# A change to a kernel

A Trainium2 kernel in raw Bass for eight cores. Each change is traced through the code before it is run; then its result is given, and at the end why.

## The inputs

From the reference program:

~~~python
kernel_name = 'mk_prb_d1_jaxref_1024_55f674'
~~~

The reference program's inputs, by name, type and shape, before any split over the cores:

~~~text
L0_attn_inputs: float32 [4, 8192, 1024]
L0_attn_W1: float32 [1024, 2048]
L0_attn_b1: float32 [2048]
L0_attn_W2: float32 [1024, 1024]
L0_attn_b2: float32 [1024]
L0_attn_conv_shared_weight: float32 [16, 15]
L0_ffn_w1: float32 [4096, 1024]
L0_ffn_conv_w: float32 [4096, 1, 3]
L0_ffn_conv_b: float32 [4096]
L0_ffn_w2: float32 [1024, 4096]
~~~

## The kernel

This version passes the check below. Parts that the changes do not touch are left out, as marked.

~~~python
import numpy as np
import ml_dtypes
from contextlib import ExitStack
import concourse.bass as bass
import concourse.mybir as mybir
from concourse.bass_utils import run_bass_kernel_spmd
F32 = mybir.dt.float32
BF16 = mybir.dt.bfloat16
FP8 = mybir.dt.float8e4
I32 = mybir.dt.int32
Alu = mybir.AluOpType
Act = mybir.ActivationFunctionType
AX = mybir.AxisListType
D = 1024
E2 = 2048
HID = 4096
KC = 8
NH = 16
NK = 15
CORE_T = 4096
PADL = 128
HALO = 128
IN_T = PADL + CORE_T + HALO
NT = 33
NO = 32
NX = 4
TW = 142
MAGIC = 12582912.0
RSQ = 1597463007.0
WIN = 256
NW = 16
HC = 32
STEPS = NW * HC
FW = 8 + WIN + 8
LAG = 14
C_MX, C_S2 = 6, 8
RND0 = 12
NU = 64
RING = 8
KEPT = 16
SUM_AT = 18
QU_FROM = 19
MU_ORDER = list(range(KEPT, NU)) + [0] + list(range(1, KEPT))
QU_LOADS = [0] + list(range(KEPT, NU))
N_LOADS = NU + len(QU_LOADS)
def load_unit(n):
    return MU_ORDER[n] if n < NU else QU_LOADS[n - NU]
def load_slot(n):
    if n < NU:
        u = MU_ORDER[n]
        if 1 <= u < KEPT:
            return u - 8 if u >= 12 else 8 + u
        return n % RING
    r = n - NU
    return r % 4 if r >= 33 else r % RING
def load_count(n):
    return sum(load_slot(m) == load_slot(n) for m in range(n + 1))
def qu_load(u):
    return MU_ORDER.index(u) if 1 <= u < KEPT else NU + QU_LOADS.index(u)
def loads_after(u):
    n0 = qu_load(u)
    later = [n for n in range(n0 + 1, N_LOADS) if load_slot(n) == load_slot(n0)]
    return later[:1]
def bg_units(p):
    if 3 <= p < SUM_AT - 1:
        i = sum(mu_step(t) for t in range(3, p))
        return [("mu", u) for u in range(i, min(NU, i + mu_step(p)))]
    if QU_FROM <= p < NT:
        i = QU_STEP * (p - QU_FROM)
        return [("qu", u) for u in range(i, i + QU_STEP)]
    return []
def mu_step(p):
    return {3: 1, 4: 3}.get(p, 5)
QU_STEP = 4
LEFT = list(range(QU_STEP * (NT - QU_FROM), NU))
def build_nc():
    nc = bass.Bass("TRN2", target_bir_lowering=False)
    ap = lambda name, shape, dt, kind: nc.dram_tensor(name, shape, dt, kind=kind).ap()
    x_h = ap("xin", [IN_T, D], F32, "ExternalInput")
    W1_h = ap("W1", [D, E2], F32, "ExternalInput")
    b1_h = ap("b1r", [128, 16], F32, "ExternalInput")
    W2_h = ap("W2", [D, D], F32, "ExternalInput")
    b2b_h = ap("b2b", [128, D], F32, "ExternalInput")
    csw_h = ap("cswr", [128, NH * NK], F32, "ExternalInput")
    w1T_h = ap("fw1t", [D, HID], F32, "ExternalInput")
# ... lines 86 to 92 left out
    scr_T = ap("scr_T", [NH, 143 * 128], BF16, "Internal")
    scr_b = ap("scr_b", [3, E2], BF16, "Internal")
    ctx = ExitStack()
    ps = lambda name, shape, dt: ctx.enter_context(nc.psum_tensor(name, shape, dt))
    sem = lambda name: ctx.enter_context(nc.semaphore(name))
    sbk = lambda c, name, shape, dt=F32: c.enter_context(nc.sbuf_tensor(name, shape, dt))
# ... lines 99 to 111 left out
    ca = ExitStack()
    sa = lambda name, shape, dt=F32: sbk(ca, name, shape, dt)
    W1s = sa("W1s", [128, KC * E2], BF16)
    xn = sa("xn", [128, D])
    xnT = sa("xnT", [128, 2 * D], BF16)
    xnb = sa("xnb", [128, D], BF16)
    nbf = sa("nbf", [128, D], BF16)
    nT = sa("nT", [128, 2 * D], BF16)
    sg = sa("sg", [128, 2 * 512])
    stg = sa("stg", [128, 4 * D])
    W2s = sa("W2s", [128, KC * D], BF16)
    convT = sa("convT", [128, KC * WIN], BF16)
    xglu = sa("xglu", [128, 5 * D], BF16)
    Tz = sa("Tz", [128, NH * TW], BF16)
    b2b = sa("b2b_c", [128, D])
    xr = sa("xr", [128, NX * D])
    rt = sa("rt", [128, 2 * D])
    brow = sa("brow", [128, 512], BF16)
    lnc = sa("lnc", [128, 2 * 24])
    ca.close()
    cf = ExitStack()
    sf = lambda name, shape, dt=F32: sbk(cf, name, shape, dt)
    tapA = sf("tapA", [128, 3 * WIN])
    y4 = sf("y4", [128, 2 * 4 * WIN])
    ab4 = sf("ab4", [128, 2 * 4 * WIN])
    mx = sf("mx", [128, 4 * WIN])
    mf = sf("mf", [128, WIN])
    srow = sf("srow", [128, WIN])
# ... lines 140 to 153 left out
    q2f = q2[:].bitcast(F32)
    land = [q1f[:, i * D:(i + 1) * D] for i in range(8)] + [q2f[:, i * D:(i + 1) * D] for i in range(8)]
    fex = rt[:, 0:240]
    fmx = rt[:, 240:256]
# ... lines 158 to 171 left out
    d_cw = sem("d_cw_consts")
    d_z = sem("d_zeros")
    d_t1 = sem("d_filter_stored")
    d_t2 = sem("d_toeplitz")
    d_w1 = [[sem(f"d_W1_{s}_{i}") for i in range(KC)] for s in range(2)]
    d_w2 = [sem(f"d_W2_{i}") for i in range(KC)]
    d_x = [sem(f"d_x{i}") for i in range(NX)]
    d_r = [sem("d_r0"), sem("d_r1")]
    d_n = [sem("d_n0"), sem("d_n1")]
    d_bg = [sem(f"d_stage{i}") for i in range(8 + 12)]
    d_nw = [sem("d_win0"), sem("d_win1")]
    d_rl = [sem("d_resid0"), sem("d_resid1")]
    d_xa = [sem("d_x_added0"), sem("d_x_added1")]
    d_o = [sem("d_out0"), sem("d_out1")]
    p_set = sem("p_memsets")
    p_rs = sem("p_rstd")
    p_ch = sem("p_chain")
    p_q = sem("p_h_scaled")
    a_exp = sem("a_exp")
    a_w1 = sem("a_W1_cast")
    a_w2 = sem("a_W2_cast")
    a_xb = sem("a_xn_bf16")
    a_xT = sem("a_xnT")
    a_sg = [sem("a_gate0"), sem("a_gate1")]
    a_cT = sem("a_convT")
    a_abs = sem("a_abs_sum")
    a_t = sem("a_w_scaled")
    a_q = sem("a_w_ternary")
    a_A = sem("a_tap_mid")
    a_h = sem("a_silu")
    a_ab = sem("a_abs_h")
    a_s2 = sem("a_s2b")
    v_ch = sem("v_chain")
    v_fs = sem("v_filter_shifted")
    v_f = sem("v_filter")
    v_bp = sem("v_b1_parts")
    v_id = sem("v_identity_f32")
    v_w1 = sem("v_W1_cast")
    v_bn = sem("v_stats")
    v_xn = sem("v_xn")
    v_n = sem("v_n_bf16")
    v_nT = sem("v_nT")
    v_gl = [sem("v_glu0"), sem("v_glu1")]
    v_r = sem("v_attn")
    v_cl = sem("v_w_clipped")
    v_sp = sem("v_scale_split")
    v_qs = sem("v_scales")
    v_B = sem("v_tap_left")
    v_Y = sem("v_taps")
# ... lines 221 to 235 left out
    def slot_buf(i):
        if i < 4:
            return stg[:, i * D:(i + 1) * D]
        return land[i + 8] if i < 8 else land[i - 8]
    xs = lambda p: xr[:, (p % NX) * D:(p % NX + 1) * D]
    xv = lambda t: t.rearrange("p (k c) -> p k c", k=KC)
    def xnT_of(p):
        return xT2 if p == 2 else xnT[:, (p % 2) * D:(p % 2 + 1) * D]
    def w1_banks(p, s):
        return (bk[2 * p], bk[2 * p + 1]) if p < 3 else (bk[2 * s], bk[2 * s + 1])
    def conv_use(p, u):
        return 4 * ((p - 3) // 2) + u + 1
    def is_conv(p):
        return p % 2 == 1 and 3 <= p <= 33
    def is_w2(p):
        return p % 2 == 0 and 4 <= p <= 34
    def sp_n(e, p):
        e.wait_ge(v_nT, p + 1)
        e.dma_start(out=scr_n[p + 1], in_=nT[:, (p % 2) * D:(p % 2 + 1) * D]).then_inc(d_n[p % 2], 16)
    def sp_r(e, t):
        e.wait_ge(v_r, 2 * t + 2)
        e.dma_start(out=scr_r[t * 128:(t + 1) * 128, :], in_=rt[:, (t % 2) * D:(t % 2 + 1) * D]).then_inc(d_r[t % 2], 16)
    def sp_x(e, p):
        if p >= NX:
            e.wait_ge(v_xn, p - NX + 1)
        e.dma_start(out=xs(p), in_=x_h[PADL + 128 * p:PADL + 128 * (p + 1), :]).then_inc(d_x[p % NX], 16)
    def w1_load(e, s, kc):
        e.dma_start(out=land[s * KC + kc].rearrange("p (h c) -> p h c", h=2),
                    in_=W1_h[kc * 128:(kc + 1) * 128, :].rearrange("p (h c) -> p h c", h=2)[:, :, s * 512:(s + 1) * 512]
                    ).then_inc(d_w1[s][kc], 16)
    def sp_win(e, w):
        if w >= 2:
            e.wait_ge(t_f1, HC * (w - 1))
        nw = nTw[:, (w % 2) * KC * FW:(w % 2 + 1) * KC * FW].rearrange("p (k c) -> p k c", k=KC)
        for i in range(2):
            e.dma_start(out=nw[:, :, 8 + 128 * i:136 + 128 * i], in_=xv(scr_n[2 * w + 1 + i])).then_inc(d_nw[w % 2], 16)
        e.dma_start(out=nw[:, :, 0:8], in_=xv(scr_n[2 * w])[:, :, 120:128]).then_inc(d_nw[w % 2], 16)
        e.dma_start(out=nw[:, :, 264:272], in_=xv(scr_n[2 * w + 3])[:, :, 0:8]).then_inc(d_nw[w % 2], 16)
    def sp_resid(e, t):
        if t >= 2:
            e.wait_ge(d_o[t % 2], 16 * (t // 2))
        o = (t % 2) * D
        e.dma_start(out=ro[:, o:o + D], in_=scr_r[t * 128:(t + 1) * 128, :]).then_inc(d_rl[t % 2], 16)
    def sp_out(e, t):
        e.wait_ge(v_o, 2 * t + 2)
        e.dma_start(out=out_h[t * 128:(t + 1) * 128, :], in_=ro[:, (t % 2) * D:(t % 2 + 1) * D]).then_inc(d_o[t % 2], 16)
    def w2_load(e, kc):
        if kc % 2 == 0:
            e.wait_ge(v_w1, kc // 2 + 1)
        else:
            e.wait_ge(a_w1, kc // 2 + 1)
        e.dma_start(out=land[kc], in_=W2_h[kc * 128:(kc + 1) * 128, :]).then_inc(d_w2[kc], 16)
    def sp(e):
        sp_x(e, 0)
        w1_load(e, 0, 0)
        sp_x(e, 1)
        w1_load(e, 0, 2)
        w1_load(e, 0, 4)
        sp_x(e, 2)
        w1_load(e, 0, 6)
        for kc in range(KC):
            w1_load(e, 1, kc)
        sp_x(e, 3)
        e.wait_ge(p_set, 4)
        e.dma_start(out=scr_n[0], in_=zrow).then_inc(d_z, 16)
        sp_n(e, 0)
        e.wait_ge(v_f, 1)
        e.dma_start(out=scr_T.rearrange("h (t c) -> t h c", c=143),
                    in_=Zs.rearrange("p (h c) -> p h c", h=NH)).then_inc(d_t1, 16)
        sp_x(e, 4)
        sp_n(e, 1)
        for kc in range(4):
            w2_load(e, kc)
        e.wait_ge(d_t1, 16)
        e.dma_start(out=Tz[:].rearrange("p (h c) -> p h c", h=NH),
                    in_=scr_T[:, 0:TW * 128].rearrange("h (t c) -> t h c", c=TW)).then_inc(d_t2, 16)
        sp_x(e, 5)
        for kc in range(4, KC):
            w2_load(e, kc)
        sp_n(e, 2)
        sp_x(e, 6)
        sp_n(e, 3)
        sp_x(e, 7)
        for p in range(3, 33):
            if is_w2(p - 1):
                sp_r(e, p - 4)
            if p + 5 < NT:
                sp_x(e, p + 5)
            if p + 1 < NT:
                sp_n(e, p + 1)
            if is_w2(p):
                sp_r(e, p - 4)
        e.wait_ge(d_n[0], 16 * 17)
        e.wait_ge(d_n[1], 16 * 16)
        sp_win(e, 0)
        sp_win(e, 1)
        sp_r(e, 29)
        sp_r(e, 30)
        sp_r(e, 31)
        e.wait_ge(d_r[0], 16 * 16)
        e.wait_ge(d_r[1], 16 * 16)
        sp_resid(e, 0)
        sp_resid(e, 1)
        for t in range(NO):
            if t % 2 == 0 and t // 2 + 2 < NW:
                sp_win(e, t // 2 + 2)
            sp_out(e, t)
            if t + 2 < NO:
                sp_resid(e, t + 2)
        e.wait_ge(d_o[0], 16 * 16)
        e.wait_ge(d_o[1], 16 * 16)
    def pool_rstd(e, p):
        c = (p % 2) * 24
        v, y, t = lnc[:, c + 14:c + 15], lnc[:, c + 15:c + 16], lnc[:, c + 16:c + 17]
        yi = y.bitcast(I32)
        e.wait_ge(v_bn, p + 1)
        base = 10 * p
        e.tensor_scalar(yi, v.bitcast(I32), -0.5, RSQ, Alu.mult, Alu.add).then_inc(p_ch, 1)
        for it in range(3):
            e.wait_ge(p_ch, base + 3 * it + 1)
            e.tensor_scalar(t, y, y, v, Alu.mult, Alu.mult).then_inc(p_ch, 1)
            e.wait_ge(p_ch, base + 3 * it + 2)
            e.tensor_scalar(t, t, -0.5, 1.5, Alu.mult, Alu.add).then_inc(p_ch, 1)
            e.wait_ge(p_ch, base + 3 * it + 3)
            e.tensor_tensor(y, y, t, Alu.mult).then_inc(p_ch, 1)
        e.wait_ge(p_ch, base + 10)
        e.nop().then_inc(p_rs, 1)
    def pool_xr(e, t):
        e.wait_ge(d_rl[t % 2], 16 * (t // 2 + 1))
        o = (t % 2) * D
        e.dma_start(out=ro[:, o:o + D], in_=x_h[PADL + t * 128:PADL + (t + 1) * 128, :],
                    accum_op=Alu.add).then_inc(d_xa[t % 2], 16)
    def pool(e):
        e.memset(onesb[:], 1.0).then_inc(p_set, 1)
        e.memset(brow[:], 0.0).then_inc(p_set, 1)
        e.memset(Zs, 0.0).then_inc(p_set, 1)
        e.memset(zrow, 0.0).then_inc(p_set, 1)
        pool_rstd(e, 0)
        e.wait_ge(v_bp, 1)
        e.dma_start(out=scr_b.rearrange("i (p c) -> p i c", p=128),
                    in_=b1p.rearrange("p (i c) -> p i c", i=3)).then_inc(d_bs, 16)
        pool_rstd(e, 1)
        e.wait_ge(d_bs, 16)
        e.wait_ge(p_set, 2)
        for i in range(3):
            e.dma_start(out=brow[i:128:32, :], in_=scr_b[i].rearrange("(q c) -> q c", q=4)).then_inc(d_br, 16)
        pool_rstd(e, 2)
        e.dma_start(out=b2b[:], in_=b2b_h[:]).then_inc(d_cw, 16)
        e.dma_start(out=cwc[:], in_=cw_h[:]).then_inc(d_cw, 16)
        e.dma_start(out=cbc[:], in_=cb_h[:]).then_inc(d_cw, 16)
        for p in range(3, NT):
            pool_rstd(e, p)
        e.wait_ge(v_r, 64)
        e.wait_ge(d_r[0], 16 * 16)
        e.wait_ge(d_r[1], 16 * 16)
        for w in range(NW):
            e.wait_ge(a_s2, w + 1)
            for c in range(8):
                ch8 = 8 * w + c
                t, hq = c // 4, c % 4
                if ch8 >= 2:
                    e.wait_ge(v_q, ch8 - 1)
# ... lines 398 to 404 left out
    def pe_tx(e, p):
        e.wait_ge(a_xb, p + 1)
        if p == 1:
            e.wait_ge(a_xT, 1)
        elif p:
            e.wait_ge(v_nT, p)
        for kc in range(KC):
            i = e.transpose(bT[:, kc * 128:(kc + 1) * 128], xnb[:, kc * 128:(kc + 1) * 128], idb[:])
        i.then_inc(t_x, 1)
    def pe_tn(e, p):
        e.wait_ge(v_n, p + 1)
        e.wait_ge(a_xT, max(p + 1, 2))
        if p == 1:
            e.wait_ge(v_nT, 1)
        for kc in range(KC):
            i = e.transpose(bT[:, kc * 128:(kc + 1) * 128], nbf[:, kc * 128:(kc + 1) * 128], idb[:])
        i.then_inc(t_n, 1)
    def w1_cast_wait(e, s, kc):
        if kc % 2 == 0:
            e.wait_ge(v_w1, 4 * s + kc // 2 + 1)
        else:
            e.wait_ge(a_w1, 4 * s + kc // 2 + 1)
    def pe_w1(e, p, s, ks):
        g, a = w1_banks(p, s)
        xT = xnT_of(p)
        for kc in ks:
            if kc == 0:
                e.wait_ge(a_xT, p + 1)
                if p >= 3:
                    e.wait_ge(v_gl[s], p)
                    e.wait_ge(v_gl[1], p - 2)
                elif s == 1:
                    e.wait_ge(v_gl[0], p + 1)
            if p == 0:
                w1_cast_wait(e, s, kc)
            lhs = xT[:, kc * 128:(kc + 1) * 128]
            w = W1s[:, kc * E2:(kc + 1) * E2]
            first = kc == 0 and (s == 0 or p < 3)
            end = p >= 3 and s == 1 and kc == KC - 1
            e.matmul(g[:, 0:512], lhs, w[:, D + 512 * s:D + 512 * s + 512], start=first, stop=end,
                     skip_group_check=True)
            i = e.matmul(a[:, 0:512], lhs, w[:, 512 * s:512 * s + 512], start=first, stop=end,
                         skip_group_check=True)
        if p >= 3 and s == 1 and ks[-1] == KC - 1:
            i.then_inc(t_w[1], 1)
    def pe_bias_half(e, p, s):
        if p == 0 and s == 0:
            e.wait_ge(d_br, 48)
            e.wait_ge(p_set, 1)
        g, a = w1_banks(p, s)
        for b, q in ((g, 2 + s), (a, s)):
            i = e.matmul(b[:, 0:512], onesb[32 * q:32 * q + 32, :], brow[32 * q:32 * q + 32, :],
                         start=False, stop=True, skip_group_check=True)
        i.then_inc(t_w[s], 1)
    def pe_bias(e, p):
        e.wait_ge(v_gl[1], p)
        for b, q in ((0, 2), (1, 0), (2, 3), (3, 1)):
            i = e.matmul(bk[b][:, 0:512], onesb[32 * q:32 * q + 32, :], brow[32 * q:32 * q + 32, :],
                         start=(b >= 2), stop=(b < 2), skip_group_check=True)
        i.then_inc(t_w[0], 1)
    def pe_conv(e, p, u):
        G = (p - 3) // 2
        n = conv_use(p, u)
        if n > 1:
            e.wait_ge(a_cT, n - 1)
        e.wait_ge(v_gl[u // 2], min(2 * G + 3, NT))
        if n == 1:
            e.wait_ge(d_t2, 16)
        for cc in range(2):
            for j, (tau, lo, hi, o) in enumerate(((2 * G, 7, 142, 0), (2 * G + 1, 0, 135, 121),
                                                  (2 * G + 2, 0, 7, 249), (2 * G - 1, 135, 142, 0))):
                if tau < 0:
                    continue
                for hp in range(2):
                    h = 4 * u + 2 * cc + hp
                    i = e.matmul(bC[hp * 64:(hp + 1) * 64, cc * 256 + o:cc * 256 + o + hi - lo],
                                 xglu[:, (tau % 5) * D + h * 64:(tau % 5) * D + (h + 1) * 64],
                                 Tz[:, h * TW + lo:h * TW + hi],
                                 start=(cc == 0 and j == 0), stop=True, skip_group_check=True)
        i.then_inc(t_cv, 1)
    def pe_w2(e, t):
        G = t // 2
        e.wait_ge(a_cT, 4 * G + 4)
        if t:
            e.wait_ge(v_r, 2 * t)
        else:
            e.wait_ge(v_gl[1], 3)
        for j in range(KC):
            if t == 0:
                e.wait_ge(a_w2, j + 1)
            lhs = convT[:, j * WIN + (t % 2) * 128:j * WIN + (t % 2 + 1) * 128]
            e.matmul(bk[4][:, 0:512], lhs, W2s[:, j * D:j * D + 512], start=(j == 0), stop=(j == KC - 1))
            i = e.matmul(bk[5][:, 0:512], lhs, W2s[:, j * D + 512:(j + 1) * D], start=(j == 0), stop=(j == KC - 1))
        i.then_inc(t_o, 1)
    def pe_f1(e, k):
        w, hc = k // HC, k % HC
        bank = f1bank[k % 3]
        if hc == 0:
            e.wait_ge(d_nw[w % 2], 64 * (w // 2 + 1))
# ... lines 504 to 509 left out
        for kc in range(KC):
# ... lines 511 to 514 left out
    def pe_f2(e, v):
        t, u = v // 16, v % 16
        s = t % 2
        b0, b1 = f2bank[s]
        if u == 0 and t >= 2:
            e.wait_ge(v_o, 2 * (t - 1))
        if v == 0:
# ... lines 522 to 533 left out
    def pe(e):
# ... lines 535 to 552 left out
        pe_w1(e, 2, 1, range(0, KC))
        pe_bias_half(e, 2, 1)
        pe_tn(e, 3)
        for p in range(3, NT):
            nx = p + 1 < NT
            if p % 2 == 1 and p >= 5:
                pe_w2(e, p - 4)
            if nx:
                pe_tx(e, p + 1)
            if is_conv(p):
                pe_conv(e, p, 0)
            if p == SUM_AT:
                e.wait_ge(v_sp, 1)
                e.wait_ge(a_cT, 4 * ((SUM_AT - 2) // 2))
                for k3 in range(3):
                    i = e.matmul(bC[:, 0:2], onesb[:], rsp[:, 2 * k3:2 * k3 + 2], start=(k3 == 0), stop=(k3 == 2))
                i.then_inc(t_sc, 1)
            pe_w1(e, p, 0, range(0, KC))
            pe_bias(e, p)
            if nx:
                pe_tn(e, p + 1)
            if is_conv(p):
                pe_conv(e, p, 1)
            if is_w2(p):
                pe_w2(e, p - 4)
            pe_w1(e, p, 1, range(0, 4))
            if is_conv(p):
                pe_conv(e, p, 2)
            pe_w1(e, p, 1, range(4, KC))
            if is_conv(p):
                pe_conv(e, p, 3)
        pe_w2(e, 29)
        for u in range(4):
            pe_conv(e, 33, u)
            pe_f1(e, u)
        pe_w2(e, 30)
# ... lines 589 to 591 left out
        for k in range(STEPS + HC + LAG):
            w, j = k // HC - 1, k % HC
            if 0 <= w < NW and j == C_MX:
                if w == 0:
                    e.wait_ge(v_id, 1)
# ... lines 597 to 615 left out
    def bg_load(e, n):
        u = load_unit(n)
        if u < 32:
            src = w1T_h[(u // 4) * 128:(u // 4 + 1) * 128, (u % 4) * D:(u % 4 + 1) * D]
        else:
            src = w2T_h[(u - 32) * 128:(u - 31) * 128, :]
        e.dma_start(out=slot_buf(load_slot(n)), in_=src).then_inc(d_bg[load_slot(n)], 16)
    def act_mu(e, n):
        buf = slot_buf(load_slot(n))
        e.wait_ge(d_bg[load_slot(n)], 16 * load_count(n))
        u = load_unit(n)
        out = buf
        if 1 <= u < KEPT:
            out = land[0]
            e.wait_ge(a_abs, n)
        e.activation(out, buf, Act.Abs, accum_out=qsum[:, u:u + 1]).then_inc(a_abs, 1)
        m = n + RING - 1
        if n == 0:
            e.wait_ge(v_w1, KC)
            e.wait_ge(a_w1, KC)
            for m in range(4, RING):
                bg_load(e, m)
        else:
            e.wait_ge(a_abs, n)
            if m == NU - KEPT + 1:
                e.wait_ge(a_w2, KC)
            if m < NU + 4:
                bg_load(e, m)
    def act_bg(e, kind, u):
        if kind == "mu":
            act_mu(e, u)
            return
        n = qu_load(u)
        buf = slot_buf(load_slot(n))
        e.wait_ge(d_bg[load_slot(n)], 16 * load_count(n))
        if u == 0:
            e.wait_ge(v_qs, 1)
        e.activation(buf, buf, Act.Copy, bias=MAGIC, scale=qsc[:, 2 + u // 32:3 + u // 32]).then_inc(a_t, 1)
        if u:
            act_bg_fin(e, u - 1)
    def act_bg_fin(e, u):
        buf = slot_buf(load_slot(qu_load(u)))
        e.wait_ge(v_cl, u + 1)
        if u < 32:
            dst = q1[:, (u // 4) * HID + (u % 4) * D:(u // 4) * HID + (u % 4 + 1) * D]
        else:
            dst = q2[:, (u - 32) * D:(u - 31) * D]
        e.activation(dst, buf, Act.Copy, bias=-MAGIC, saturate=False).then_inc(a_q, 1)
        if u >= 1:
            for n in loads_after(u - 1):
                e.wait_ge(a_q, u)
                bg_load(e, n)
    def act_xb(e, p):
        e.wait_ge(v_xn, p + 1)
        if p:
            e.wait_ge(t_x, p)
        e.activation(xnb[:], xn[:], Act.Copy).then_inc(a_xb, 1)
    def act_xT(e, p):
        e.wait_ge(t_x, p + 1)
        if p >= 3:
            e.wait_ge(t_w[1], p - 1)
        e.activation(xnT_of(p), bT[:], Act.Copy).then_inc(a_xT, 1)
    def act_sig(e, p, s):
        e.wait_ge(t_w[s], p + 1)
        if p:
            e.wait_ge(v_gl[s], p)
        e.activation(sg[:, s * 512:(s + 1) * 512], w1_banks(p, s)[0][:, 0:512], Act.Sigmoid).then_inc(a_sg[s], 1)
    def act_cv(e, p, u):
        n = conv_use(p, u)
        e.wait_ge(t_cv, n)
        if u == 0 and n > 1:
            e.wait_ge(t_o, 2 * ((p - 3) // 2))
        e.activation(convT[:, 2 * u * WIN:(2 * u + 2) * WIN], bC[:, 0:512], Act.Copy).then_inc(a_cT, 1)
    def act_A(e, k):
        hc = k % HC
        bank = f1bank[k % 3]
        e.wait_ge(t_f1, k + 1)
        if k >= 3:
            e.wait_ge(v_Y, k - 2)
        e.activation(tapA[:, (k % 3) * WIN:(k % 3 + 1) * WIN], bank[:, 1:1 + WIN], Act.Identity,
                     bias=cbc[:, hc:hc + 1], scale=cwc[:, hc * 3 + 1:hc * 3 + 2]).then_inc(a_A, 1)
    def act_silu(e, Q):
        w, q = Q // 8, Q % 8
        e.wait_ge(v_Y, 4 * Q + 4)
        if w >= 2 and q == 0:
            e.wait_ge(p_q, 8 * (w - 1))
        if Q == 8:
            e.wait_ge(d_r[0], 16 * 16)
            e.wait_ge(d_r[1], 16 * 16)
        e.activation(h2[w % 2][:, q * 1024:(q + 1) * 1024], y4[:, (Q % 2) * 1024:(Q % 2 + 1) * 1024],
                     Act.Silu).then_inc(a_h, 1)
    def act_abs(e, Q):
        w, q = Q // 8, Q % 8
        e.wait_ge(a_h, Q + 1)
        if Q >= 2:
            e.wait_ge(v_m, 7 * ((Q - 2) // 8) + max((Q - 2) % 8, 1))
        e.activation(ab4[:, (Q % 2) * 1024:(Q % 2 + 1) * 1024], h2[w % 2][:, q * 1024:(q + 1) * 1024],
                     Act.Abs).then_inc(a_ab, 1)
    def act_w1(e, s, ks):
        for kc in ks:
            e.wait_ge(d_w1[s][kc], 16)
            e.activation(W1s[:, kc * E2:(kc + 1) * E2].rearrange("p (h c) -> p h c", h=2)[:, :, s * 512:(s + 1) * 512],
                         land[s * KC + kc].rearrange("p (h c) -> p h c", h=2), Act.Copy).then_inc(a_w1, 1)
    def act(e):
        e.dma_start(out=idb[:], in_=idb_h[:]).then_inc(d_id, 16)
        e.dma_start(out=b1f, in_=b1_h[:]).then_inc(d_b1, 16)
        e.dma_start(out=fex, in_=csw_h[:]).then_inc(d_c, 16)
        for kc in range(1, KC, 2):
            w1_load(e, 0, kc)
        e.wait_ge(v_fs, 1)
        e.activation(fex, fex, Act.Exp).then_inc(a_exp, 1)
        act_xb(e, 0)
        act_w1(e, 0, (1,))
        act_xT(e, 0)
        act_w1(e, 0, (3,))
        act_xb(e, 1)
        act_xT(e, 1)
        act_w1(e, 0, (5, 7))
        act_sig(e, 0, 0)
        act_xb(e, 2)
        act_sig(e, 1, 0)
        act_xT(e, 2)
        act_w1(e, 1, (1, 3))
        act_sig(e, 2, 0)
        act_xb(e, 3)
        act_w1(e, 1, (5, 7))
        act_sig(e, 0, 1)
        act_sig(e, 1, 1)
        act_xT(e, 3)
        act_xb(e, 4)
        e.wait_ge(d_t1, 16)
        e.wait_ge(d_z, 16)
        for n in range(4):
            bg_load(e, n)
        for p in range(3, 34):
            units = bg_units(p)
            conv = is_conv(p) and p < NT
            if 1 <= p <= NT:
                act_sig(e, p - 1, 1)
            if is_conv(p - 1):
                act_cv(e, p - 1, 3)
            if conv:
                for kind, u in units[0:1]:
                    act_bg(e, kind, u)
            if p + 1 < NT:
                act_xT(e, p + 1)
            if conv:
                act_cv(e, p, 0)
                for kind, u in units[1:2]:
                    act_bg(e, kind, u)
            elif p < NT:
                for kind, u in units[0:1]:
                    act_bg(e, kind, u)
                act_sig(e, p, 0)
                for kind, u in units[1:2]:
                    act_bg(e, kind, u)
            if p < NT and conv:
                act_sig(e, p, 0)
                act_cv(e, p, 1)
                if p + 2 < NT:
                    act_xb(e, p + 2)
                act_cv(e, p, 2)
                for kind, u in units[2:]:
                    act_bg(e, kind, u)
            else:
                if p + 2 < NT:
                    act_xb(e, p + 2)
                for kind, u in units[2:]:
                    act_bg(e, kind, u)
            if p == 3:
                for kc in range(KC):
                    e.wait_ge(d_w2[kc], 16)
                    e.activation(W2s[:, kc * D:(kc + 1) * D], land[kc], Act.Copy).then_inc(a_w2, 1)
        e.wait_ge(t_w[1], NT)
        e.wait_ge(v_gl[1], NT)
        e.wait_ge(d_n[0], 16 * 17)
        e.wait_ge(d_n[1], 16 * 16)
        for u in range(4):
            act_cv(e, 33, u)
            act_A(e, u)
        for k in range(STEPS + HC + LAG):
            w, j = k // HC - 1, k % HC
            if 4 <= k < STEPS:
                act_A(e, k)
            if 4 <= k < 4 + len(LEFT):
                act_bg(e, "qu", LEFT[k - 4])
            if k == 4 + len(LEFT):
                act_bg_fin(e, NU - 1)
            if k >= 4 and k % 4 == 0 and k // 4 - 1 < STEPS // 4:
                act_silu(e, k // 4 - 1)
            if k >= 4 and k % 4 == 1 and k // 4 - 1 < STEPS // 4:
                act_abs(e, k // 4 - 1)
            if 0 <= w < NW and j == C_S2:
                e.wait_ge(t_s2, w + 1)
                if w >= 2:
                    e.wait_ge(p_q, 8 * (w - 1))
                e.activation(s2b[:, (w % 2) * WIN:(w % 2 + 1) * WIN], bC[:, 256:512], Act.Copy).then_inc(a_s2, 1)
    chain = [0]
    def ch(i):
        chain[0] += 1
        i.then_inc(v_ch, 1)
    def cw(e):
        e.wait_ge(v_ch, chain[0])
    def dve_filter_shift(e):
        f3 = fex.rearrange("p (a b) -> p a b", b=NK)
        m3 = fmx.rearrange("p (a b) -> p a b", b=1)
        e.wait_ge(d_c, 16)
        ch(e.reduce_max(m3, f3, AX.X))
        cw(e)
        e.tensor_sub(f3, f3, m3.to_broadcast([128, NH, NK])).then_inc(v_fs, 1)
    def dve_filter(e):
        f3 = fex.rearrange("p (a b) -> p a b", b=NK)
        m3 = fmx.rearrange("p (a b) -> p a b", b=1)
        e.wait_ge(a_exp, 1)
        ch(e.reduce_sum(m3, f3, AX.X))
        cw(e)
        ch(e.reciprocal(fmx, fmx))
        cw(e)
        e.wait_ge(p_set, 3)
        e.tensor_mul(Zs.rearrange("p (a b) -> p a b", b=143)[:, :, 0:NK], f3,
                     m3.to_broadcast([128, NH, NK])).then_inc(v_f, 1)
    def dve_b1_parts(e):
        hi, mid, lo = b1p[:, 0:16], b1p[:, 16:32], b1p[:, 32:48]
        e.wait_ge(d_b1, 16)
        ch(e.tensor_copy(hi, b1f))
        cw(e)
        ch(e.tensor_copy(b1m, hi))
        cw(e)
        ch(e.tensor_sub(b1f, b1f, b1m))
        cw(e)
        ch(e.tensor_copy(mid, b1f))
        cw(e)
        ch(e.tensor_copy(b1m, mid))
        cw(e)
        ch(e.tensor_sub(b1f, b1f, b1m))
        cw(e)
        e.tensor_copy(lo, b1f).then_inc(v_bp, 1)
    def dve_w1(e, s, ks):
        for kc in ks:
            e.wait_ge(d_w1[s][kc], 16)
            e.tensor_copy(W1s[:, kc * E2:(kc + 1) * E2].rearrange("p (h c) -> p h c", h=2)[:, :, s * 512:(s + 1) * 512],
                          land[s * KC + kc].rearrange("p (h c) -> p h c", h=2)).then_inc(v_w1, 1)
    def ln_a(e, p):
        c = (p % 2) * 24
        e.wait_ge(d_x[p % NX], 16 * (p // NX + 1))
        ch(e.bn_stats(lnc[:, c:c + 6], xs(p)[:, 0:512]))
        ch(e.bn_stats(lnc[:, c + 6:c + 12], xs(p)[:, 512:1024]))
        cw(e)
        ch(e.bn_aggr(lnc[:, c + 12:c + 14], lnc[:, c:c + 12]))
        cw(e)
        e.tensor_scalar_add(lnc[:, c + 14:c + 15], lnc[:, c + 13:c + 14], 1e-5).then_inc(v_bn, 1)
    def ln_b(e, p):
        c = (p % 2) * 24
        e.wait_ge(p_rs, p + 1)
        if p:
            e.wait_ge(v_n, p)
        e.tensor_scalar(xn[:], xs(p), lnc[:, c + 12:c + 13], lnc[:, c + 15:c + 16],
                        Alu.subtract, Alu.mult).then_inc(v_xn, 1)
        e.wait_ge(v_xn, p + 1)
        ch(e.reduce_max(lnc[:, c + 17:c + 18], xn[:], AX.X, apply_absolute_value=True))
        cw(e)
        ch(e.tensor_scalar(lnc[:, c + 18:c + 19], lnc[:, c + 17:c + 18], 1e-5, 1.0 / 127.0, Alu.max, Alu.mult))
        cw(e)
        ch(e.reciprocal(lnc[:, c + 19:c + 20], lnc[:, c + 18:c + 19]))
        cw(e)
    def ln_c(e, p):
        c = (p % 2) * 24
        e.wait_ge(a_xb, p + 1)
        ch(e.tensor_scalar(xn[:], xn[:], lnc[:, c + 19:c + 20], MAGIC, Alu.mult, Alu.add))
        cw(e)
        if p:
            e.wait_ge(t_n, p)
        e.tensor_scalar(nbf[:], xn[:], MAGIC, lnc[:, c + 18:c + 19], Alu.subtract, Alu.mult).then_inc(v_n, 1)
    def dve_nT(e, p):
        e.wait_ge(t_n, p + 1)
        if p >= 2:
            e.wait_ge(d_n[p % 2], 16 * (p // 2))
        e.tensor_copy(nT[:, (p % 2) * D:(p % 2 + 1) * D], bT[:]).then_inc(v_nT, 1)
    def dve_glu(e, p, s):
        e.wait_ge(a_sg[s], p + 1)
        n = p - 5
        if n >= 0:
            G = (n - 1) // 2 + 1 if n % 2 else n // 2
            e.wait_ge(t_cv, min(4 * G + 2 * s + 2, 64))
        e.tensor_tensor(xglu[:, (p % 5) * D + 512 * s:(p % 5) * D + 512 * s + 512],
                        w1_banks(p, s)[1][:, 0:512], sg[:, s * 512:(s + 1) * 512], Alu.mult).then_inc(v_gl[s], 1)
    def dve_r(e, t):
        e.wait_ge(t_o, t + 1)
        if t == 0:
            e.wait_ge(d_cw, 48)
            e.wait_ge(d_bs, 16)
            e.wait_ge(v_f, 1)
        if t >= 2:
            e.wait_ge(d_r[t % 2], 16 * (t // 2))
        r = rt[:, (t % 2) * D:(t % 2 + 1) * D]
        e.tensor_add(r[:, 0:512], bk[4][:, 0:512], b2b[:, 0:512]).then_inc(v_r, 1)
        e.tensor_add(r[:, 512:1024], bk[5][:, 0:512], b2b[:, 512:1024]).then_inc(v_r, 1)
    def dve_clip(e, kind, u):
        if kind == "mu":
            return
        buf = slot_buf(load_slot(qu_load(u)))
        e.wait_ge(a_t, u + 1)
        e.tensor_scalar(buf, buf, MAGIC + 1.0, MAGIC - 1.0, Alu.min, Alu.max).then_inc(v_cl, 1)
    def dve_scales_split(e):
        e.wait_ge(a_abs, NU)
        S = qsc[:, 0:2]
# ... lines 922 to 937 left out
    def dve_scales(e):
        e.wait_ge(t_sc, 1)
        ch(e.tensor_scalar(qsc[:, 0:2], bC[:, 0:2], 1.0 / (HID * D), 1e-5, Alu.mult, Alu.max))
        cw(e)
        ch(e.reciprocal(qsc[:, 2:4], qsc[:, 0:2]))
        e.wait_ge(d_cw, 48)
        ch(e.tensor_scalar_mul(cwc[:], cwc[:], qsc[:, 0:1]))
        cw(e)
        e.nop().then_inc(v_qs, 1)
    def dve_taps(e, k):
        hc = k % HC
        bank = f1bank[k % 3]
        A = tapA[:, (k % 3) * WIN:(k % 3 + 1) * WIN]
        Y = y4[:, (k % 8) * WIN:(k % 8 + 1) * WIN]
        e.wait_ge(a_A, k + 1)
        e.scalar_tensor_tensor(A, bank[:, 0:WIN], cwc[:, hc * 3:hc * 3 + 1], A, Alu.mult, Alu.add).then_inc(v_B, 1)
        e.wait_ge(v_B, k + 1)
        if k >= 8 and k % 4 == 0:
            e.wait_ge(a_h, k // 4 - 1)
        e.scalar_tensor_tensor(Y, bank[:, 2:2 + WIN], cwc[:, hc * 3 + 2:hc * 3 + 3], A,
                               Alu.mult, Alu.add).then_inc(v_Y, 1)
    def dve_max(e, Q):
# ... lines 960 to 968 left out
        else:
            e.wait_ge(v_m, 7 * w + q - 1)
            e.tensor_max(mx[:], mx[:], b1 if q % 2 else b0).then_inc(v_m, 1)
        if q == 7:
            e.wait_ge(v_m, 7 * w + 7)
# ... lines 974 to 996 left out
    def dve_round(e, c8):
        t, hq = c8 // 4, c8 % 4
        e.wait_ge(p_q, c8 + 1)
        if t >= 2:
            e.wait_ge(t_f2, 16 * (t - 2) + 4 * (hq + 1))
        o = ((t % 2) * HC + 8 * hq) * 128
        e.tensor_scalar(n2T[:, o:o + 1024], qt[:, (c8 % 2) * D:(c8 % 2 + 1) * D], MAGIC, MAGIC,
                        Alu.add, Alu.subtract).then_inc(v_q, 1)
    def dve_out(e, t):
        w = t // 2
        e.wait_ge(t_f2, 16 * (t + 1))
        e.wait_ge(d_xa[t % 2], 16 * (t // 2 + 1))
        if t % 2 == 0:
            cw(e)
        ec = fcol[:, (w % 2) * 8 + 6 + t % 2:(w % 2) * 8 + 7 + t % 2]
        r = ro[:, (t % 2) * D:(t % 2 + 1) * D]
        b = f2bank[t % 2]
        for i in range(2):
            rr = r[:, i * 512:(i + 1) * 512]
            e.scalar_tensor_tensor(rr, b[i][:, 0:512], ec, rr, Alu.mult, Alu.add).then_inc(v_o, 1)
    def dve(e):
        ln_a(e, 0)
        ln_a(e, 1)
        dve_b1_parts(e)
        dve_filter_shift(e)
        ln_b(e, 0)
        dve_w1(e, 0, (0,))
        ln_c(e, 0)
        dve_w1(e, 0, (2,))
        ln_b(e, 1)
        ln_a(e, 2)
        dve_w1(e, 0, (4, 6))
        dve_nT(e, 0)
        ln_c(e, 1)
        dve_glu(e, 0, 0)
        ln_b(e, 2)
        dve_nT(e, 1)
        dve_glu(e, 1, 0)
        dve_filter(e)
        ln_c(e, 2)
        dve_w1(e, 1, (0, 2))
        dve_nT(e, 2)
        ln_a(e, 3)
        dve_glu(e, 2, 0)
        dve_w1(e, 1, (4, 6))
        ln_a(e, 4)
        ln_b(e, 3)
        dve_glu(e, 0, 1)
        ln_c(e, 3)
        dve_glu(e, 1, 1)
        ln_b(e, 4)
        dve_nT(e, 3)
        ln_c(e, 4)
        ln_a(e, 5)
        e.tensor_copy(idf[:], idb[:]).then_inc(v_id, 1)
        for p in range(3, NT + 1):
            units = bg_units(p)
            dve_glu(e, p - 1, 1)
            if p + 3 < NT:
                ln_a(e, p + 3)
            if p == SUM_AT:
                dve_scales(e)
            for kind, u in units[0:1]:
                dve_clip(e, kind, u)
            if p % 2 == 0:
                if p < NT:
                    dve_glu(e, p, 0)
                if p + 1 < NT:
                    dve_nT(e, p + 1)
                if p + 2 < NT:
                    ln_b(e, p + 2)
                for kind, u in units[1:2]:
                    dve_clip(e, kind, u)
                if is_w2(p):
                    dve_r(e, p - 4)
            else:
                if p + 2 < NT:
                    ln_b(e, p + 2)
                for kind, u in units[1:2]:
                    dve_clip(e, kind, u)
                if p < NT:
                    dve_glu(e, p, 0)
                if p + 1 < NT:
                    dve_nT(e, p + 1)
                if is_w2(p - 1):
                    dve_r(e, p - 4)
            if p + 2 < NT:
                ln_c(e, p + 2)
            for kind, u in units[2:]:
                dve_clip(e, kind, u)
            if p == SUM_AT - 1:
                dve_scales_split(e)
        for k in range(STEPS + HC + LAG + 4):
            if k < STEPS:
                dve_taps(e, k)
            if 4 <= k < 4 + len(LEFT):
                dve_clip(e, "qu", LEFT[k - 4])
            if k == 4:
                dve_r(e, 30)
            if k == 6:
                dve_r(e, 31)
            if k >= 6 and (k - 6) % 4 == 0 and (k - 6) // 4 < STEPS // 4:
                dve_max(e, (k - 6) // 4)
            w, j = k // HC - 1, k % HC
            if 0 <= w < NW and j == C_MX - 1:
                dve_s2(e, w)
            c8 = k - HC - RND0
            if c8 >= 0 and c8 % 4 == 0 and c8 // 4 < 8 * NW:
                dve_round(e, c8 // 4)
            t = k - HC - LAG - 17
            if t >= 0 and t % 16 == 0 and t // 16 < NO:
                dve_out(e, t // 16)
    with nc.Block() as block:
        @block.sync
        def _(e):
            sp(e)
        @block.vector
        def _(e):
            dve(e)
        @block.scalar
        def _(e):
            act(e)
        @block.gpsimd
        def _(e):
            pool(e)
        @block.tensor
        def _(e):
            pe(e)
# ... lines 1125 to 1142 left out
    def csw_rep(flip):
        c = csw if flip else csw[:, ::-1]
        return np.ascontiguousarray(np.broadcast_to(c.reshape(1, NH * NK), (128, NH * NK)))
    def cw_rep(flip):
        c = fcw[:, 0, ::-1] if flip else fcw[:, 0, :]
        return np.ascontiguousarray(c.reshape(HC, 128, 3).transpose(1, 0, 2).reshape(128, HC * 3))
# ... lines 1149 to 1168 left out
def kernel(L0_attn_inputs, L0_attn_W1, L0_attn_b1, L0_attn_W2, L0_attn_b2,
# ... lines 1170 to 1177 left out
    B, S, _ = x.shape
# ... lines 1179 to 1188 left out
~~~

## The check

Each version is built for the chip and then run in the instruction-level simulator with its race detector on. The run must end, and the outputs must be finite and agree with the reference within bounds. A version can fail by a data race, a semaphore race, a deadlock, NaN or inf, wrong values, a read of memory that it has not written, or a refusal by the build. The simulator fills memory that was never written with NaN and refuses most reads of bytes that still belong to an earlier tile. The race detector takes semaphore waits and drains, with what follows from them, as order. Queue order serves between TensorE's matmuls and transposes, except in the row-tile case below; on another engine it does not order a compute instruction's write after an earlier compute instruction's read, whatever the distance. It also counts as data races, when nothing orders them, two engines on one PSUM bank and 32-partition quadrant, reads included; two matmuls from different row tiles of one tiling mode into one bank and quadrant; and two Pool instructions in which different Q7 cores both read or both write the same 16 partitions, the cores being counted from each operand's start partition. A wait on an engine's compute instruction covers its earlier compute instructions. Most reads of SBUF or PSUM bytes last written under another tensor's name are refused, padding included.

## Change 1, to the kernel above

~~~diff
--- before.py
+++ after.py
@@ -38,8 +38,8 @@
 NU = 64
 RING = 8
 KEPT = 16
-SUM_AT = 18
-QU_FROM = 19
+SUM_AT = 17
+QU_FROM = 18
 MU_ORDER = list(range(KEPT, NU)) + [0] + list(range(1, KEPT))
 QU_LOADS = [0] + list(range(KEPT, NU))
 N_LOADS = NU + len(QU_LOADS)
@@ -62,17 +62,18 @@
     later = [n for n in range(n0 + 1, N_LOADS) if load_slot(n) == load_slot(n0)]
     return later[:1]
 def bg_units(p):
-    if 3 <= p < SUM_AT - 1:
-        i = sum(mu_step(t) for t in range(3, p))
+    if 4 <= p < SUM_AT - 1:
+        i = sum(mu_step(t) for t in range(4, p))
         return [("mu", u) for u in range(i, min(NU, i + mu_step(p)))]
     if QU_FROM <= p < NT:
         i = QU_STEP * (p - QU_FROM)
         return [("qu", u) for u in range(i, i + QU_STEP)]
     return []
 def mu_step(p):
-    return {3: 1, 4: 3}.get(p, 5)
+    return {4: 4, 15: 5}.get(p, 5 + p % 2)
 QU_STEP = 4
 LEFT = list(range(QU_STEP * (NT - QU_FROM), NU))
+LEFT_AT = [7 + 4 * i for i in range(len(LEFT))]
 def build_nc():
     nc = bass.Bass("TRN2", target_bir_lowering=False)
     ap = lambda name, shape, dt, kind: nc.dram_tensor(name, shape, dt, kind=kind).ap()
@@ -189,7 +190,6 @@
     p_q = sem("p_h_scaled")
     a_exp = sem("a_exp")
     a_w1 = sem("a_W1_cast")
-    a_w2 = sem("a_W2_cast")
     a_xb = sem("a_xn_bf16")
     a_xT = sem("a_xnT")
     a_sg = [sem("a_gate0"), sem("a_gate1")]
@@ -207,6 +207,8 @@
     v_bp = sem("v_b1_parts")
     v_id = sem("v_identity_f32")
     v_w1 = sem("v_W1_cast")
+    p_w1 = sem("p_W1_cast")
+    p_w2 = sem("p_W2_cast")
     v_bn = sem("v_stats")
     v_xn = sem("v_xn")
     v_n = sem("v_n_bf16")
@@ -287,25 +289,24 @@
         e.dma_start(out=land[kc], in_=W2_h[kc * 128:(kc + 1) * 128, :]).then_inc(d_w2[kc], 16)
     def sp(e):
         sp_x(e, 0)
+        sp_x(e, 1)
         w1_load(e, 0, 0)
-        sp_x(e, 1)
-        w1_load(e, 0, 2)
-        w1_load(e, 0, 4)
         sp_x(e, 2)
-        w1_load(e, 0, 6)
+        for kc in range(2, KC, 2):
+            w1_load(e, 0, kc)
         for kc in range(KC):
             w1_load(e, 1, kc)
         sp_x(e, 3)
         e.wait_ge(p_set, 4)
         e.dma_start(out=scr_n[0], in_=zrow).then_inc(d_z, 16)
-        sp_n(e, 0)
         e.wait_ge(v_f, 1)
         e.dma_start(out=scr_T.rearrange("h (t c) -> t h c", c=143),
                     in_=Zs.rearrange("p (h c) -> p h c", h=NH)).then_inc(d_t1, 16)
         sp_x(e, 4)
-        sp_n(e, 1)
+        sp_n(e, 0)
         for kc in range(4):
             w2_load(e, kc)
+        sp_n(e, 1)
         e.wait_ge(d_t1, 16)
         e.dma_start(out=Tz[:].rearrange("p (h c) -> p h c", h=NH),
                     in_=scr_T[:, 0:TW * 128].rearrange("h (t c) -> t h c", c=TW)).then_inc(d_t2, 16)
@@ -325,10 +326,13 @@
                 sp_n(e, p + 1)
             if is_w2(p):
                 sp_r(e, p - 4)
+            if p in (24, 28):
+                e.wait_ge(d_z, 16)
+                e.wait_ge(d_n[0], 16 * 3)
+                e.wait_ge(d_n[1], 16 * 3)
+                sp_win(e, (p - 24) // 4)
         e.wait_ge(d_n[0], 16 * 17)
         e.wait_ge(d_n[1], 16 * 16)
-        sp_win(e, 0)
-        sp_win(e, 1)
         sp_r(e, 29)
         sp_r(e, 30)
         sp_r(e, 31)
@@ -360,6 +364,13 @@
             e.tensor_tensor(y, y, t, Alu.mult).then_inc(p_ch, 1)
         e.wait_ge(p_ch, base + 10)
         e.nop().then_inc(p_rs, 1)
+    def pool_w1(e, kc):
+        e.wait_ge(d_w1[1][kc], 16)
+        e.tensor_copy(W1s[:, kc * E2:(kc + 1) * E2].rearrange("p (h c) -> p h c", h=2)[:, :, 512:1024],
+                      land[KC + kc].rearrange("p (h c) -> p h c", h=2)).then_inc(p_w1, 1)
+    def pool_w2(e, kc):
+        e.wait_ge(d_w2[kc], 16)
+        e.tensor_copy(W2s[:, kc * D:(kc + 1) * D], land[kc]).then_inc(p_w2, 1)
     def pool_xr(e, t):
         e.wait_ge(d_rl[t % 2], 16 * (t // 2 + 1))
         o = (t % 2) * D
@@ -380,11 +391,16 @@
         for i in range(3):
             e.dma_start(out=brow[i:128:32, :], in_=scr_b[i].rearrange("(q c) -> q c", q=4)).then_inc(d_br, 16)
         pool_rstd(e, 2)
+        for kc in range(0, KC, 2):
+            pool_w1(e, kc)
         e.dma_start(out=b2b[:], in_=b2b_h[:]).then_inc(d_cw, 16)
         e.dma_start(out=cwc[:], in_=cw_h[:]).then_inc(d_cw, 16)
         e.dma_start(out=cbc[:], in_=cb_h[:]).then_inc(d_cw, 16)
         for p in range(3, NT):
             pool_rstd(e, p)
+            if p in (5, 6):
+                for kc in range(4 * (p - 5), 4 * (p - 4)):
+                    pool_w2(e, kc)
         e.wait_ge(v_r, 64)
         e.wait_ge(d_r[0], 16 * 16)
         e.wait_ge(d_r[1], 16 * 16)
@@ -421,7 +437,7 @@
         i.then_inc(t_n, 1)
     def w1_cast_wait(e, s, kc):
         if kc % 2 == 0:
-            e.wait_ge(v_w1, 4 * s + kc // 2 + 1)
+            e.wait_ge(p_w1 if s else v_w1, kc // 2 + 1)
         else:
             e.wait_ge(a_w1, 4 * s + kc // 2 + 1)
     def pe_w1(e, p, s, ks):
@@ -491,7 +507,7 @@
             e.wait_ge(v_gl[1], 3)
         for j in range(KC):
             if t == 0:
-                e.wait_ge(a_w2, j + 1)
+                e.wait_ge(p_w2, j + 1)
             lhs = convT[:, j * WIN + (t % 2) * 128:j * WIN + (t % 2 + 1) * 128]
             e.matmul(bk[4][:, 0:512], lhs, W2s[:, j * D:j * D + 512], start=(j == 0), stop=(j == KC - 1))
             i = e.matmul(bk[5][:, 0:512], lhs, W2s[:, j * D + 512:(j + 1) * D], start=(j == 0), stop=(j == KC - 1))
@@ -559,16 +575,19 @@
                 pe_w2(e, p - 4)
             if nx:
                 pe_tx(e, p + 1)
-            if is_conv(p):
+            if is_conv(p) and p != SUM_AT:
                 pe_conv(e, p, 0)
             if p == SUM_AT:
                 e.wait_ge(v_sp, 1)
-                e.wait_ge(a_cT, 4 * ((SUM_AT - 2) // 2))
+                e.wait_ge(a_cT, 4 * ((SUM_AT - 3) // 2))
                 for k3 in range(3):
                     i = e.matmul(bC[:, 0:2], onesb[:], rsp[:, 2 * k3:2 * k3 + 2], start=(k3 == 0), stop=(k3 == 2))
                 i.then_inc(t_sc, 1)
             pe_w1(e, p, 0, range(0, KC))
             pe_bias(e, p)
+            if p == SUM_AT:
+                e.wait_ge(v_qs, 1)
+                pe_conv(e, p, 0)
             if nx:
                 pe_tn(e, p + 1)
             if is_conv(p):
@@ -631,14 +650,14 @@
         e.activation(out, buf, Act.Abs, accum_out=qsum[:, u:u + 1]).then_inc(a_abs, 1)
         m = n + RING - 1
         if n == 0:
-            e.wait_ge(v_w1, KC)
+            e.wait_ge(p_w1, KC // 2)
             e.wait_ge(a_w1, KC)
             for m in range(4, RING):
                 bg_load(e, m)
         else:
             e.wait_ge(a_abs, n)
             if m == NU - KEPT + 1:
-                e.wait_ge(a_w2, KC)
+                e.wait_ge(p_w2, KC)
             if m < NU + 4:
                 bg_load(e, m)
     def act_bg(e, kind, u):
@@ -722,23 +741,24 @@
         e.dma_start(out=fex, in_=csw_h[:]).then_inc(d_c, 16)
         for kc in range(1, KC, 2):
             w1_load(e, 0, kc)
+        act_w1(e, 0, (1,))
         e.wait_ge(v_fs, 1)
         e.activation(fex, fex, Act.Exp).then_inc(a_exp, 1)
         act_xb(e, 0)
-        act_w1(e, 0, (1,))
+        act_w1(e, 0, (3,))
         act_xT(e, 0)
-        act_w1(e, 0, (3,))
+        act_w1(e, 0, (5,))
         act_xb(e, 1)
         act_xT(e, 1)
-        act_w1(e, 0, (5, 7))
+        act_w1(e, 0, (7,))
         act_sig(e, 0, 0)
         act_xb(e, 2)
         act_sig(e, 1, 0)
         act_xT(e, 2)
         act_w1(e, 1, (1, 3))
         act_sig(e, 2, 0)
+        act_w1(e, 1, (5, 7))
         act_xb(e, 3)
-        act_w1(e, 1, (5, 7))
         act_sig(e, 0, 1)
         act_sig(e, 1, 1)
         act_xT(e, 3)
@@ -782,10 +802,6 @@
                     act_xb(e, p + 2)
                 for kind, u in units[2:]:
                     act_bg(e, kind, u)
-            if p == 3:
-                for kc in range(KC):
-                    e.wait_ge(d_w2[kc], 16)
-                    e.activation(W2s[:, kc * D:(kc + 1) * D], land[kc], Act.Copy).then_inc(a_w2, 1)
         e.wait_ge(t_w[1], NT)
         e.wait_ge(v_gl[1], NT)
         e.wait_ge(d_n[0], 16 * 17)
@@ -797,9 +813,9 @@
             w, j = k // HC - 1, k % HC
             if 4 <= k < STEPS:
                 act_A(e, k)
-            if 4 <= k < 4 + len(LEFT):
-                act_bg(e, "qu", LEFT[k - 4])
-            if k == 4 + len(LEFT):
+            if k in LEFT_AT:
+                act_bg(e, "qu", LEFT[LEFT_AT.index(k)])
+            if k == LEFT_AT[-1] + 2:
                 act_bg_fin(e, NU - 1)
             if k >= 4 and k % 4 == 0 and k // 4 - 1 < STEPS // 4:
                 act_silu(e, k // 4 - 1)
@@ -1016,35 +1032,33 @@
             e.scalar_tensor_tensor(rr, b[i][:, 0:512], ec, rr, Alu.mult, Alu.add).then_inc(v_o, 1)
     def dve(e):
         ln_a(e, 0)
+        dve_b1_parts(e)
         ln_a(e, 1)
-        dve_b1_parts(e)
         dve_filter_shift(e)
+        ln_a(e, 2)
+        dve_w1(e, 0, (0,))
         ln_b(e, 0)
-        dve_w1(e, 0, (0,))
         ln_c(e, 0)
         dve_w1(e, 0, (2,))
         ln_b(e, 1)
-        ln_a(e, 2)
         dve_w1(e, 0, (4, 6))
+        dve_filter(e)
         dve_nT(e, 0)
         ln_c(e, 1)
         dve_glu(e, 0, 0)
         ln_b(e, 2)
         dve_nT(e, 1)
         dve_glu(e, 1, 0)
-        dve_filter(e)
+        ln_a(e, 3)
         ln_c(e, 2)
-        dve_w1(e, 1, (0, 2))
         dve_nT(e, 2)
-        ln_a(e, 3)
+        ln_b(e, 3)
         dve_glu(e, 2, 0)
-        dve_w1(e, 1, (4, 6))
+        ln_c(e, 3)
         ln_a(e, 4)
-        ln_b(e, 3)
         dve_glu(e, 0, 1)
-        ln_c(e, 3)
+        ln_b(e, 4)
         dve_glu(e, 1, 1)
-        ln_b(e, 4)
         dve_nT(e, 3)
         ln_c(e, 4)
         ln_a(e, 5)
@@ -1065,10 +1079,10 @@
                     dve_nT(e, p + 1)
                 if p + 2 < NT:
                     ln_b(e, p + 2)
+                if is_w2(p):
+                    dve_r(e, p - 4)
                 for kind, u in units[1:2]:
                     dve_clip(e, kind, u)
-                if is_w2(p):
-                    dve_r(e, p - 4)
             else:
                 if p + 2 < NT:
                     ln_b(e, p + 2)
@@ -1089,8 +1103,8 @@
         for k in range(STEPS + HC + LAG + 4):
             if k < STEPS:
                 dve_taps(e, k)
-            if 4 <= k < 4 + len(LEFT):
-                dve_clip(e, "qu", LEFT[k - 4])
+            if k in LEFT_AT:
+                dve_clip(e, "qu", LEFT[LEFT_AT.index(k)])
             if k == 4:
                 dve_r(e, 30)
             if k == 6:
~~~

### Trace

1. The diff in order.
 - Constants: `SUM_AT` 17, `QU_FROM` 18, a new `bg_units`/`mu_step` schedule, and `LEFT_AT`.
 - Semaphores: `a_w2` removed, `p_w1` and `p_w2` added.
 - SP: loads reordered, `sp_n(0)`/`sp_n(1)` later, and `sp_win` 0 and 1 issued at p = 24 and 28 (nTw, scr_n, d_n, d_z).
 - Pool: `pool_w1` (land[8..15] even kc into W1s) and `pool_w2` (land[0..7] into W2s).
 - PE: waits renamed to p_w1 and p_w2. The scale sum moves to p = 17 on bank bC, with conv unit 0 after it.
 - ACT: waits renamed, casts reordered, the W2 cast removed, leftover units moved to `LEFT_AT`.
 - DVE: prologue reordered (ln_a, ln_b, ln_c on lnc, xn, nbf), W1 s=1 casts removed, `dve_r` before the clip, clips at `LEFT_AT`.

2. Background counts. `mu_step` over p = 4..15 gives 4, 6, 5, 6, 5, 6, 5, 6, 5, 6, 5, 5, which sum to 64. `dve_scales_split` at p = 16 waits `a_abs` for NU = 64, all issued by p = 15. Ternary units run p = 18..32, 15 × 4 = 60, so LEFT = 60..63 and LEFT_AT = 7, 11, 15, 19. ACT at k = 7 runs unit 60, then `act_bg_fin(59)`, whose clip ran in the main loop. The last finish is at k = 21, after the clip at k = 19. The counts agree.

3. Scale sum at p = 17. Does bank bC get overwritten while in use? PE waits `a_cT` for 4·7 = 28; convs at p = 3, 5, ..., 15 make 7 × 4 = 28. After the sum come `pe_w1(17, 0)`, `pe_bias(17)`, `wait_ge(v_qs, 1)`, then conv unit 0. DVE runs `dve_glu(16, 1)`, `ln_a(20)`, `dve_scales`, which needs only `t_sc`. `pe_bias(17)` needs `v_gl[1]` 17, which is that glu, issued earlier on DVE. ACT's `act_cv(17, 0)` waits for the conv. There is no cycle, and `v_qs` orders DVE's read of bC before the conv write.

4. Early windows. Window 0 reads scr_n[0..3], window 1 scr_n[2..5]. scr_n[5] comes from `sp_n(4)`, the third increment of `d_n[0]`, so 48 covers it; odd tiles 1 and 3 are within `d_n[1]` 48. `dve_nT(p)` waits for the store two tiles earlier, so increments of one parity do not overlap. `d_z` covers scr_n[0]. nTw's address is in omitted lines, so overlap with phase-a tensors at p = 24 cannot be judged there.

5. Casts on Pool. `tensor_copy` from SBUF f32 to SBUF bf16 involves no PSUM, which suits GpSimd. All operands start at partition 0, so each Q7 core keeps its own 16 partitions. `w1_cast_wait` for s=1 takes `p_w1` kc//2+1, i.e. 1..4; for s=0, `v_w1` 1..4. `w2_load` asks `v_w1` up to 4, and DVE still makes four casts. `act_mu(0)` waits `p_w1` 4 and `a_w1` 8 before refilling land[12..15]. The first reuse of land[1] is load m = 49, guarded by `p_w2` 8. All closed.

6. Can `pool_w2` at p = 5, 6 deadlock with `pe_w2(0)` at PE p = 4? It needs `pool_rstd(6)`, hence `v_bn` 7, from `ln_a(6)` at DVE p = 3. That precedes `dve_r(0)` at p = 4, and `sp_x(6)` waits only `v_xn` 3 behind early SP work. Nothing loops back.

7. DVE prologue. The new order starts `ln_a(0)`, `dve_b1_parts`, `ln_a(1)`, `dve_filter_shift`, `ln_a(2)`, `dve_w1(0,(0,))`, `ln_b(0)`. The statistics buffer is `lnc`, [128, 2·24], with `c = (p % 2) * 24`. Tiles 0 and 2 both have c = 0, so is tile 0 finished with its columns when `ln_a(2)` runs?
 - `ln_a(0)` writes columns 0..11, mean and variance in 12..13, and variance plus epsilon in 14, then `v_bn` = 1.
 - `pool_rstd(0)` waits `v_bn` 1 and reads column 14 as `v`, in the seed and in three Newton steps: `e.tensor_scalar(t, y, y, v, Alu.mult, Alu.mult)`. It signals `p_rs` 1 at the end.
 - `ln_a(2)` rewrites columns 0..14 of that half.

8. What orders `ln_a(2)`'s write of column 14 after Pool's reads? Its waits are `d_x[2]` ≥ 16 and `v_ch`, DVE's own chain. `sp_x(2)` has no wait, since 2 < NX. `dve_filter_shift` waits `d_c` and `v_ch`; `dve_b1_parts` waits `d_b1` and `v_ch`. None comes from Pool. DVE's first wait on `p_rs` is inside `ln_b(0)`, after `ln_a(2)`. Formerly `ln_a(2)` followed `ln_b(1)`, itself after `ln_b(0)` with its `p_rs` 1 wait. The engines are independent processors with only semaphores between them, as the Trainium skill's "Trainium Architecture — The Big Picture" says. So Pool's reads of lnc[:, 14:15] and DVE's write of it are unordered.

9. Same place, value side. `bn_aggr` in `ln_a(2)` overwrites column 12, the mean. `ln_b(0)` then subtracts `lnc[:, 12:13]`, now tile 2's mean, from tile 0. That is a wrong result on every schedule, in addition to the race. The later calls were checked: `ln_a(3)` follows `ln_c(1)`, `ln_a(4)` follows `ln_c(2)`, `ln_a(5)` follows `ln_c(3)`. Only tile 2 is too early.

10. Remaining prologue. ACT casts 1, 3, 5, 7 each wait only their own load. `dve_filter` before `dve_nT(0)` waits `a_exp` and `p_set`, neither depending on nT. SP's `v_f` wait before `sp_n(0)` holds up only `dve_nT(2)`, which comes after the filter. PE's opening lines are left out. No other fault appears in the printed code.

11. Weighing. `ln_a(2)` overwrites the shared half of lnc while `pool_rstd(0)` may still be reading column 14, with no semaphore path between them. The detector judges by order, so it should flag this regardless of timing, early in the run and before outputs are compared. The stale mean would also spoil the values, but only at the comparison. Forecast: a data race on lnc between Pool and DVE.

Verdict before the run: it fails with a data race (chance of passing: 3 in 100).

### Result

The version failed with a data race.

~~~text
RaceCondition: Single-core race (core 0)
WRITE(lnc) without proper synchronization with prior op READ(lnc) which is Pool instruction #16, but this WRITE is only synchronized with Pool instructions through #4.
Prior Instruction I-8539 :  PL TensorScalarPtr out=[dt.float32@lnc_set+16:[[48, 128], [1, 1]]] in=[dt.float32@lnc_set+15:[[48, 128], [1, 1]], dt.float32@lnc_set+15:[[48, 128], [1, 1]], dt.float32@lnc_set+14:[[48, 128], [1, 1]]] op0=AluOpType.mult reverse0=False op1=AluOpType.mult reverse1=False apply_transpose=False is_tensor_scalar_addr=False is_scalar_tensor_tensor=False is_tensor_tensor_scan=False negate_second_output=False  update:S[p_chain]++1
Current Instruction I-528 : DVE TensorScalarPtr out=[dt.float32@lnc_set+14:[[48, 128], [1, 1]]] in=[dt.float32@lnc_set+13:[[48, 128], [1, 1]], 0.00001] op0=AluOpType.add reverse0=False op1=AluOpType.bypass reverse1=False apply_transpose=False is_tensor_scalar_addr=False is_scalar_tensor_tensor=False is_tensor_tensor_scan=False negate_second_output=False  update:S[v_stats]++1
~~~

## Trying a fix

Steps 7 and 8 found it: Pool instruction #16 reads column 14 (`lnc_set+14`, update `p_chain`), while the DVE instruction writing column 14 with update `v_stats` is `ln_a(e, 2)`, ordered only through Pool instruction #4. The repair needs `ln_b(e, 0)` first, for its `p_rs` wait and mean read.

~~~diff
--- before.py
+++ after.py
@@ -1036,7 +1036,7 @@
         ln_a(e, 1)
         dve_filter_shift(e)
-        ln_a(e, 2)
         dve_w1(e, 0, (0,))
         ln_b(e, 0)
+        ln_a(e, 2)
         ln_c(e, 0)
         dve_w1(e, 0, (2,))
~~~

`ln_b(0)` waits `p_rs` 1, and its `v_xn` wait completes the read of columns 12 and 15 before `ln_a(2)` writes. `ln_c(0)` needs only columns 18 and 19, which `ln_a(2)` leaves alone. No count changes, and `sp_x(2)` waits for nothing. `ln_a(3)`, `ln_a(4)` and `ln_a(5)` already follow the matching `ln_b`. The remaining risk is a hidden second fault, chiefly the address of `nTw` for the early windows, or the left-out PE opening. Chance of passing: 80 in 100.

The patched version passed the check.

The run confirms that `ln_a(e, 2)` after `ln_b(e, 0)` closes the race, and no second fault showed in the simulator; the patched version was not run on a chip. The patch cures the fault. It gives up only taking tile 2's statistics before tile 0 is normalized; a third set of columns, used by `ln_a`, `ln_b`, `ln_c` and `pool_rstd`, should keep that, but it was not run.

## Why change 1 failed

The rule is that a write must be ordered after every earlier read of the same bytes; here `ln_a(e, 2)` on DVE writes column 14, which `pool_rstd(e, 0)` on Pool reads. The Trainium skill's "Trainium Architecture — The Big Picture" says that engines synchronize only through semaphores. Before the change, `ln_a(e, 2)` came after `ln_b(e, 0)` and `ln_b(e, 1)`, so the `p_rs` wait protected it. A chip would be harmed: `bn_aggr` for tile 2 overwrites the mean before `ln_b(e, 0)` reads it, in DVE's own order (not run).

The trace in hindsight. Steps 7 and 8 decided it.

Two side remarks are too narrow, though neither changes the verdict. Step 3 says `dve_scales` needs only `t_sc`; it also waits `d_cw` 48, which `dve_r(e, 0)` has already waited for. Step 10 says SP's `v_f` wait holds up only `dve_nT(2)`; it also holds up the SP work queued after it, such as `sp_x(e, 4)` for `ln_a(e, 4)`, but that call too comes after `dve_filter`.

Recounted: the `mu` units sum to 64, the ternary units to 60, leaving 60 to 63; seven convs of four give 28; scr_n[5] is the third `d_n[0]` increment, 48.

The failing run does not show step 9's stale mean, since it stopped at the race; the code settles it, and in the patched version `ln_b(e, 0)` reads the mean before `ln_a(e, 2)` rewrites it. Step 4 left the address of nTw open and step 10 PE's opening lines. The patched version keeps the early windows and the rest of the prologue and passes in the simulator.

To carry over. When a prologue is reordered so that a stage for a later tile runs sooner, check each buffer indexed by `p % n`: every consumer of the bytes to be rewritten, for the tile that last held the slot, on other engines and on its own, must come before the new write. A wait may give that order directly or through other waits, but no wait helps where a consumer on the writer's own engine comes later in program order, as `ln_b(e, 0)` did here.
